# Earlier start of the first expert's up-projection: DVE shares the row preparation, and the PE schedule tables are re-cut for experts 0 and 1

A Trainium2 kernel in raw Bass, reviewed for correctness before it was run.

## The reference

~~~python
import numpy as np
import jax
import jax.numpy as jnp
def _softmax(x, axis=-1):
    return jax.nn.softmax(x, axis=axis)
def _gelu(x):
    return jax.nn.gelu(x, approximate=True)
def _silu(x):
    return jax.nn.silu(x)
def _sigmoid(x):
    return jax.nn.sigmoid(x)
def _layernorm(x, axis=-1, eps=1e-05):
    m = jnp.mean(x, axis=axis, keepdims=True)
    v = jnp.var(x, axis=axis, keepdims=True)
    return (x - m) / jnp.sqrt(v + eps)
def _scatter_add(tgt, idx, src, axis=0):
    return tgt.at[idx].add(src)
def _segment_sum(src, seg, n):
    return jax.ops.segment_sum(src, seg, n)
kernel_name = 'mk_xattn_ffn_d1_seqx_r4_a3f61a'
def setup_inputs(seed: int=0):
    np.random.seed(seed)
    _w = jnp.asarray
    def _rec_inputs():
        import jax
        import jax.numpy as jnp
        _rk = jax.random.key(seed)
        x = -0.0002928 + 1 * jax.random.normal(jax.random.fold_in(_rk, 1), (2, 1024, 256), jnp.float32)
        _lenS = 1024 - jax.random.randint(jax.random.fold_in(_rk, 7), (2,), 0, max(1, 1024 // 4) + 1, jnp.int32)
        _lenS2 = 64 - jax.random.randint(jax.random.fold_in(_rk, 8), (2,), 0, max(1, 64 // 4) + 1, jnp.int32)
        _ctx_1024P = jax.random.normal(jax.random.fold_in(_rk, 11), (2, 16, 256), jnp.float32)
        _ctx_1024c = jax.random.dirichlet(jax.random.fold_in(_rk, 511), 0.3 * jnp.ones((16,), jnp.float32), (2, 64))
        _ctx_1024t = jnp.einsum('bsk,bkd->bsd', _ctx_1024c, _ctx_1024P)
        _ctx_1024t = _ctx_1024t * jax.lax.rsqrt(jnp.mean(jnp.square(_ctx_1024t)) + 1e-12) * 0.953939
        ctx_1024 = -1.39393e-06 + 0.999914 * (_ctx_1024t + 0.3 * jax.random.normal(jax.random.fold_in(_rk, 611), (2, 64, 256), jnp.float32))
        return (x, ctx_1024)
    x, ctx_1024 = _rec_inputs()
    def _L0_xattn_setup():
        import jax, jax.numpy as jnp
        import numpy as np
        B, S, C = (2, 512, 256)
        H, D = (16, 64)
        key = jax.random.key(seed)
        ks = jax.random.split(key, 8)
        scale_in = 1.0 / np.sqrt(C)
        scale_hd = 1.0 / np.sqrt(H * D)
        return {'inputs_q': jax.random.normal(ks[0], (B, S, C), jnp.float32), 'inputs_kv': jax.random.normal(ks[1], (B, S, C), jnp.float32), 'is_training': 0, 'Wq': jax.random.normal(ks[2], (C, H, D), jnp.float32) * scale_in, 'Wk': jax.random.normal(ks[3], (C, H, D), jnp.float32) * scale_in, 'Wv': jax.random.normal(ks[4], (C, H, D), jnp.float32) * scale_in, 'Wth1': jax.random.normal(ks[5], (H, H), jnp.float32) / np.sqrt(H), 'Wth2': jax.random.normal(ks[6], (H, H), jnp.float32) / np.sqrt(H), 'Wo': jax.random.normal(ks[7], (H, D, C), jnp.float32) * scale_hd}
    _L0_xattn_all = _L0_xattn_setup()
    _L0_xattn_in = {k: v for k, v in _L0_xattn_all.items() if k in ('Wq', 'Wk', 'Wv', 'Wth1', 'Wth2', 'Wo')}
    del _L0_xattn_all
    def _L0_ffn_setup():
        import jax, jax.numpy as jnp
        import numpy as np
        LN_EPS = 1e-05
        def layer_norm(x, g, b):
            mu = jnp.mean(x, axis=-1, keepdims=True)
            var = jnp.var(x, axis=-1, keepdims=True)
            return (x - mu) / jnp.sqrt(var + LN_EPS) * g + b
        def balanced_assignment(scores):
            T, E = scores.shape
            C = T // E
            taken = jnp.zeros((T,), dtype=bool)
            parts = []
            for e in range(E):
                s = jnp.where(taken, -jnp.inf, scores[:, e])
                _, idx = jax.lax.top_k(s, C)
                parts.append(idx)
                taken = taken.at[idx].set(True)
            return jnp.concatenate(parts)
        key = jax.random.key(seed)
        ks = jax.random.split(key, 4)
        B, S, D, F, E = (4, 512, 256, 1024, 8)
        return {'x': jax.random.normal(ks[0], (B, S, D), dtype=jnp.float32), 'centroids': jax.random.normal(ks[1], (E, D), dtype=jnp.float32) * 0.1, 'ln_g': jnp.ones((D,), dtype=jnp.float32), 'ln_b': jnp.zeros((D,), dtype=jnp.float32), 'w1': jax.random.normal(ks[2], (E, D, F), dtype=jnp.float32) * 0.02, 'b1': jnp.zeros((E, F), dtype=jnp.float32), 'w2': jax.random.normal(ks[3], (E, F, D), dtype=jnp.float32) * 0.02, 'b2': jnp.zeros((E, D), dtype=jnp.float32)}
    _L0_ffn_all = _L0_ffn_setup()
    _L0_ffn_in = {k: v for k, v in _L0_ffn_all.items() if k in ('centroids', 'ln_g', 'ln_b', 'w1', 'b1', 'w2', 'b2')}
    del _L0_ffn_all
    return {'x': x, 'ctx_1024': ctx_1024, 'L0_xattn_Wq': _L0_xattn_in['Wq'], 'L0_xattn_Wk': _L0_xattn_in['Wk'], 'L0_xattn_Wv': _L0_xattn_in['Wv'], 'L0_xattn_Wth1': _L0_xattn_in['Wth1'], 'L0_xattn_Wth2': _L0_xattn_in['Wth2'], 'L0_xattn_Wo': _L0_xattn_in['Wo'], 'L0_ffn_centroids': _L0_ffn_in['centroids'], 'L0_ffn_ln_g': _L0_ffn_in['ln_g'], 'L0_ffn_ln_b': _L0_ffn_in['ln_b'], 'L0_ffn_w1': _L0_ffn_in['w1'], 'L0_ffn_b1': _L0_ffn_in['b1'], 'L0_ffn_w2': _L0_ffn_in['w2'], 'L0_ffn_b2': _L0_ffn_in['b2']}
def reference(x, ctx_1024, L0_xattn_Wq, L0_xattn_Wk, L0_xattn_Wv, L0_xattn_Wth1, L0_xattn_Wth2, L0_xattn_Wo, L0_ffn_centroids, L0_ffn_ln_g, L0_ffn_ln_b, L0_ffn_w1, L0_ffn_b1, L0_ffn_w2, L0_ffn_b2):
    import jax
    import jax.numpy as jnp
    def _L0_xattn_ref(inputs_q, inputs_kv, is_training, Wq, Wk, Wv, Wth1, Wth2, Wo):
        import jax, jax.numpy as jnp
        import numpy as np
        B, S, C = (2, 512, 256)
        H, D = (16, 64)
        q = jnp.einsum('bqc,chd->bqhd', inputs_q, Wq) / jnp.sqrt(jnp.asarray(D, inputs_q.dtype))
        k = jnp.einsum('bkc,chd->bkhd', inputs_kv, Wk)
        v = jnp.einsum('bkc,chd->bkhd', inputs_kv, Wv)
        attn = jnp.einsum('bqhd,bkhd->bhqk', q, k)
        attn = jnp.einsum('bhqk,hi->biqk', attn, Wth1)
        attn = jax.nn.softmax(attn, axis=-1)
        attn = jnp.einsum('bhqk,hi->biqk', attn, Wth2)
        out = jnp.einsum('bhqk,bkhd->bqhd', attn, v)
        return jnp.einsum('bqhd,hdc->bqc', out, Wo)
    def _L0_ffn_ref(x, centroids, ln_g, ln_b, w1, b1, w2, b2):
        import jax, jax.numpy as jnp
        import numpy as np
        LN_EPS = 1e-05
        def layer_norm(x, g, b):
            mu = jnp.mean(x, axis=-1, keepdims=True)
            var = jnp.var(x, axis=-1, keepdims=True)
            return (x - mu) / jnp.sqrt(var + LN_EPS) * g + b
        def balanced_assignment(scores):
            T, E = scores.shape
            C = T // E
            taken = jnp.zeros((T,), dtype=bool)
            parts = []
            for e in range(E):
                s = jnp.where(taken, -jnp.inf, scores[:, e])
                _, idx = jax.lax.top_k(s, C)
                parts.append(idx)
                taken = taken.at[idx].set(True)
            return jnp.concatenate(parts)
        D = x.shape[-1]
        feat = x.reshape(-1, D)
        T = feat.shape[0]
        E = centroids.shape[0]
        C = T // E
        norm = layer_norm(feat, ln_g, ln_b)
        scores = jax.lax.stop_gradient(norm @ centroids.T)
        sort_by_expert = balanced_assignment(scores)
        routed = feat[sort_by_expert].reshape(E, C, D)
        h = layer_norm(routed, ln_g, ln_b)
        h = jax.nn.gelu(jnp.einsum('ecd,edf->ecf', h, w1) + b1[:, None, :])
        h = jnp.einsum('ecf,efd->ecd', h, w2) + b2[:, None, :]
        out = routed + h
        inv = jnp.zeros((T,), dtype=jnp.int32).at[sort_by_expert].set(jnp.arange(T, dtype=jnp.int32))
        return out.reshape(T, D)[inv].reshape(x.shape)
    x = x + _L0_xattn_ref(_layernorm(x, axis=-1), ctx_1024, 0, L0_xattn_Wq, L0_xattn_Wk, L0_xattn_Wv, L0_xattn_Wth1, L0_xattn_Wth2, L0_xattn_Wo)
    x = x + _L0_ffn_ref(_layernorm(x, axis=-1), L0_ffn_centroids, L0_ffn_ln_g, L0_ffn_ln_b, L0_ffn_w1, L0_ffn_b1, L0_ffn_w2, L0_ffn_b2)
    return x
_drawn_inputs = setup_inputs
def setup_inputs(seed=0):
    import zlib
    import numpy as np
    out = dict(_drawn_inputs(seed))
    spreads = {'L0_ffn_ln_g': (1.0, 0.2),
     'L0_ffn_ln_b': (0.0, 0.8),
     'L0_ffn_b1': (0.0, 0.466),
     'L0_ffn_b2': (0.0, 0.1)}
    factors = {}
    for name, (base, spread) in spreads.items():
        noise = np.random.default_rng([zlib.crc32(name.encode()), seed]).standard_normal(out[name].shape)
        drawn = base * np.exp(spread * noise) if base else spread * noise
        out[name] = jnp.asarray(drawn.astype(out[name].dtype))
    for name, factor in factors.items():
        out[name] = (out[name] * factor).astype(out[name].dtype)
    return out
~~~

## The kernel before

This version passed the check below.

Parts that the change does not touch are left out, as marked.

~~~python
import concourse.bass as bass
from concourse import mybir
from contextlib import ExitStack
P = 128
B, Q, C = 2, 1024, 256
K, H, D = 64, 16, 64
T = B * Q // P
CC = C // P
HD = H * D
K8 = 8
KG = K // K8
GROUPS = B * KG
COLS = H * K
E, F = 8, 1024
FC = F // P
CAP = B * Q // E
ST = CAP // P
ROUNDS, BITS = 8, 4
NT = 2 ** BITS
NS = P // NT
T2 = T // NS
DIRECT = 2
FIRST = 2 ** (DIRECT * BITS)
GB = 4
BASE = 2.0 ** 23
BASE_BITS = 0x4B000000
LO = 16
EPS = 1e-5
WARM, BUSY = 12, 3
TAKEN = -3.0e38
C_ID, C_TRI, C_I8, C_IOTA, C_TOK, C_SM, C_EX, C_W, C_OH, C_END = 0, 128, 256, 264, 280, 296, 312, 440, 568, 584
V_ONE, V_PEN, V_MPRE, V_SLT, V_SLOT, V_SHL = 64, 96, 112, 128, 144, 160
A_TOT, A_RANK, A_CAND, A_BITS, A_NEG, A_SHI = 256, 288, 336, 338, 340, 342
def build(nc, x, xT, ctxT, wqT, wk, wv, wo, wth1, wth2T, centT, gb, w1, b1, w2, b2, consts, iconsts, digits, out):
    f32, f32r, bf16, i32 = mybir.dt.float32, mybir.dt.float32r, mybir.dt.bfloat16, mybir.dt.int32
    ALU, ACT, AX = mybir.AluOpType, mybir.ActivationFunctionType, mybir.AxisListType
    ds = bass.ds
    rows_dram = nc.dram_tensor("rows_scratch", (B * Q, 2 * C), f32, kind="Internal").ap()
    with ExitStack() as top:
        def sb(name, shape, dt=f32, ctx=top):
            return ctx.enter_context(nc.sbuf_tensor(name, shape, dt))
        def sem(name):
            return top.enter_context(nc.semaphore(name))
        pair = [top.enter_context(nc.psum_tensor(f"pair{i}", [P, 1024], f32)) for i in range(4)]
# ... lines 45 to 72 left out
        G = sb("G", [P, GB, ST, 2 * C])
# ... lines 74 to 86 left out
        S = sb("S", [P, E, T])
        M = sb("M", [P, NT, T])
# ... lines 89 to 92 left out
        GE = sb("GE", [P, 2 * T], bf16)
        INC = sb("INC", [P, 2 * T], bf16)
        SEL = sb("SEL", [P, T])
# ... lines 96 to 100 left out
        SLT = sb("SLT", [P, T])
# ... lines 102 to 108 left out
        with ExitStack() as prep:
            wrep = sb("wrep", [P, 2, H], f32, prep)
            mix = sb("mix", [P, 2, H, K8], f32, prep)
            AB = sb("AB", [P, 2, CC, GROUPS, H, K8], f32, prep)
# ... lines 113 to 119 left out
            ABT = sb("ABT", [P, 2, GROUPS, C], f32, prep)
# ... lines 121 to 140 left out
        s_ln, s_yn, s_res = sem("ln_steps"), sem("yn_made"), sem("residual_made")
        s_row = [sem("row_stored_even"), sem("row_stored_odd")]
        s_yT, s_yTs, s_scp, s_sc = sem("yn_transposed"), sem("ynT_copied"), sem("scores_in_psum"), sem("scores_made")
        r_m, r_tr, r_cnt, r_tot = sem("masked_scores"), sem("scores_spread"), sem("counted"), sem("totals_made")
        r_j, r_int, r_neg, r_bits, r_cand = (sem("r_" + n) for n in ("sum", "sum_int", "neg", "bits", "cand"))
        r_ge, r_inc, r_rank, r_sel = sem("r_ge"), sem("r_inc"), sem("r_rank"), sem("r_sel")
        r_slt, r_slot, r_hl, r_pen1, r_pen, r_mpre = (sem("r_" + n) for n in ("slt", "slot", "hl", "pen1", "pen", "mpre"))
        r_loh, r_hoh, r_htk, r_init = sem("r_loh"), sem("r_hoh"), sem("r_htk"), sem("r_init")
        r_R, r_Rt, r_Rx, r_Rxm = sem("r_R"), sem("r_Rt"), sem("r_Rx"), sem("r_Rxm")
        r_idx = sem("r_idx")
        r_hist, r_hist0, r_first, r_firstj, r_firsts, r_atl = (sem("r_" + n) for n in ("hist", "hist_cleared", "first_totals", "first_sum", "first_state", "at_least"))
        e_w1 = [sem("w1_even"), sem("w1_odd")]
        e_w1h, e_w1l = sem("w1_high"), sem("w1_rest")
        e_w2 = [sem("w2_even"), sem("w2_odd")]
        e_g = [sem(f"gathered{i}") for i in range(GB * ST)]
        e_gT, e_yT, e_yl, e_h, e_hs = sem("rows_transposed"), sem("rowsT_copied"), sem("rowsT_rest"), sem("hidden_in_psum"), sem("hidden_made")
        e_o, e_rb, e_fin = sem("expert_out"), sem("residual_bias"), sem("rows_final")
        e_out = [sem(f"rows_scattered{i}") for i in range(GB * ST)]
        block = top.enter_context(nc.Block())
        def wait(eng, s, val):
            if isinstance(val, int) and val <= 0:
                return
            eng.wait_ge(s, val)
        def wait_alone(eng, s, val):
            wait(eng, s, val)
            if not isinstance(val, int):
                eng.nop(nofuse=True)
        def steps(eng, first, loop_from, loop_to, last, step):
            for i in range(first, loop_from):
                step(i, i % 2)
            with eng.Fori(loop_from, loop_to - 1, 2) as i:
                step(i, loop_from % 2)
                step(i + 1, 1 - loop_from % 2)
            for i in range(loop_to, last):
                step(i, i % 2)
        def live(t, n=T):
            return not isinstance(t, int) or 0 <= t < n
        def first_part(e):
            return 6 if e == 0 else 4
        def searches(k):
            return 0 <= k < E - 1
        def par(t, u, lag):
            return (u - lag) % 2
        A_FIRST, A_LOOP, A_LOOP_END, A_LAST = -1, 5, 15, T + 4
        DRAIN = T
        SLOTS = E + 3
        W1_PARTS = 4
        def is_last(t):
            return isinstance(t, int) and t == T - 1
        def probs_bank(t, g):
            return bank[g] if is_last(t) else bank[4 + g]
        def attn_bank(t):
            return bank[2] if is_last(t) else bank[6]
        def score_bank(t):
            return bank[3] if is_last(t) else bank[7]
        def count_bytes(eng, t):
            return eng.scalar_tensor_tensor(hist[:], dig[:, 0, :], S[:, 0, ds(t, 1)], hist[:], ALU.is_le, ALU.add)
# ... lines 198 to 205 left out
        MIXED, LATE, FILLS = 36, 44, 52
        MIXED_BANK = (4, 5, 6, 7, 2, 3, 4, 5, 6, 7, 4, 5, 4, 5, 6, 7)
# ... lines 208 to 244 left out
        def _(sp):
# ... lines 246 to 256 left out
            sp.dma_start(cent[:], centT.rearrange("(c p) e -> p c e", p=P)).then_inc(s_in["small"], 16)
            sp.dma_start(gbs[:], gb.rearrange("p (a c) -> p a c", a=2)).then_inc(s_in["small"], 16)
            sp.dma_start(b1s[:], b1).then_inc(s_in["small"], 16)
            sp.dma_start(dig[:], digits.unsqueeze(0).to_broadcast([P, 2, FIRST])).then_inc(s_in["dig"], 16)
# ... lines 261 to 279 left out
            for e in range(2, E):
                v = e % 2
                if e + 1 < E:
                    load_w1(e + 1)
                sp.wait_ge(e_o, ST * (e - 1))
                sp.dma_start(w2s[:, v], w2[e].rearrange("(c p) f -> p c f", p=P)).then_inc(e_w2[v], 16)
        @block.gpsimd
        def _(pool):
# ... lines 288 to 302 left out
            def first_bytes(t):
                wait(pool, s_sc, t + 1)
                wait_alone(pool, r_hist, t)
                nc.gpsimd.tensor_tensor(first_score[:], S[:, 0, ds(t, 1)], one[:], ALU.mult).then_inc(r_atl, 1)
                wait_alone(pool, r_atl, 2 * t + 1)
                nc.gpsimd.tensor_scalar(atleast[:], dig[:, 0, :], first_score[:], 1.0, ALU.is_le, ALU.mult).then_inc(r_atl, 1)
                wait_alone(pool, r_atl, 2 * t + 2)
                nc.gpsimd.tensor_tensor(hist[:], hist[:], atleast[:], ALU.add).then_inc(r_hist, 1)
            def second_norm(t, v):
                col = [sc[:, v, n:n + 1] for n in range(7)]
# ... lines 313 to 317 left out
                n = 5 * t
                nc.gpsimd.tensor_scalar(col[0], var, 1.0, EPS, ALU.mult, ALU.add).then_inc(s_ln, 1)
                nc.gpsimd.tensor_scalar(col[1], var, 1.0 + EPS, EPS * EPS, ALU.mult, ALU.add).then_inc(s_ln, 1)
                wait_alone(pool, s_ln, n + 2)
                nc.gpsimd.tensor_tensor(sc[:, v, 2:4], sc[:, v, 0:2], mhalf[:, 0:2], ALU.pow).then_inc(s_ln, 1)
                wait_alone(pool, s_ln, n + 3)
                nc.gpsimd.tensor_scalar(sc[:, v, 4:6], sc[:, v, 2:4], m, -1.0, ALU.mult, ALU.mult).then_inc(s_ln, 1)
                nc.gpsimd.tensor_scalar(col[6], col[2], 1.0, 1.0, ALU.mult, ALU.add).then_inc(s_ln, 1)
            def attn(s, u):
                t = s + 1
                if live(t):
# ... lines 329 to 331 left out
                    nc.gpsimd.tensor_tensor(xTp[:, 1, v, :].rearrange("p (c n) -> p c n", c=CC), xTs[:, :, ds(t * P, P)],
                                            xTp[:, 0, v, :].bitcast(f32).rearrange("p (c n) -> p c n", c=CC),
                                            ALU.subtract).then_inc(s_xTs, 1)
                if isinstance(s, int) and s in (-1, 0):
                    x_root(s + 1)
# ... lines 337 to 360 left out
            def token_rows(e):
                pool.wait_ge(r_hoh, e + 1)
                if e > 0:
                    pool.wait_ge(r_R, e)
                nc.gpsimd.tensor_tensor(Htk[:], Hoh[:], tok.unsqueeze(2).to_broadcast([P, T, LO]), ALU.mult).then_inc(r_htk, 1)
            def gather(e):
                b = e % GB
                pool.wait_ge(r_idx, e + 1)
                for a in range(ST):
                    if e >= GB:
                        pool.wait_ge(e_out[ST * b + a], 16 * (e // GB))
                    pool.indirect_dma_start(
                        out=G[:, b, a, :], out_offset=None, in_=rows_dram,
                        in_offset=bass.IndirectOffsetOnAxis(ap=idx[:, e, a:a + 1], axis=0),
                    ).then_inc(e_g[ST * b + a], 16)
            def w1_rest(e, v, part):
                if part == 0:
                    pool.wait_ge(e_w1h, e + 1)
                c, half = part // 2, slice(part % 2 * F // 2, (part % 2 + 1) * F // 2)
                nc.gpsimd.tensor_tensor(w1p[:, 1, v, c, half], w1s[:, v, c, half], w1p[:, 0, v, c, half].bitcast(f32),
                                        ALU.subtract).then_inc(e_w1l, 1)
            def y_rest(e, v):
                for c in range(CC):
                    pool.wait_ge(e_yT, 4 * e + 2 * c + 2)
                    nc.gpsimd.tensor_tensor(yT[:, 1, v, c, :], yF[:, c, :], yT[:, 0, v, c, :].bitcast(f32),
                                            ALU.subtract).then_inc(e_yl, 1)
            def bias(e):
                b = e % GB
                for a in range(ST):
                    pool.wait_ge(e_g[ST * b + a], 16 * (e // GB + 1))
                    nc.gpsimd.tensor_tensor(G[:, b, a, C:], G[:, b, a, C:], b2s[:, e, :], ALU.add).then_inc(e_rb, 1)
            def scatter(e):
                b = e % GB
                for a in range(ST):
                    pool.wait_ge(e_fin, ST * e + a + 1)
                    pool.indirect_dma_start(
                        out=out, out_offset=bass.IndirectOffsetOnAxis(ap=idx[:, e, a:a + 1], axis=0),
                        in_=G[:, b, a, C:], in_offset=None).then_inc(e_out[ST * b + a], 16)
            for k in range(SLOTS):
                e = k - 1
                if k == 0:
                    for part in range(W1_PARTS):
                        w1_rest(0, 0, part)
                if 0 <= e < E:
                    v = e % 2
                    token_rows(e)
                    if e > 0:
                        w1_rest(e, v, 0)
                    gather(e)
                    if e > 0:
                        for part in range(1, W1_PARTS):
                            w1_rest(e, v, part)
                    y_rest(e, v)
                    bias(e)
                if 0 <= k - 3 < E:
                    scatter(k - 3)
            for i in range(GB * ST):
                pool.wait_ge(e_out[i], 16 * E // GB)
        @block.scalar
        def _(act):
            def mixed_high(f):
                act.wait_ge(s_fill, f + 1)
                nc.scalar.activation(mixed(f, 0), fill_bank(f)[:], ACT.Copy).then_inc(s_evA, 1)
            def x_high(t, v):
                nc.scalar.activation(xTp[:, 0, v, :].rearrange("p (c n) -> p c n", c=CC), xTs[:, :, ds(t * P, P)],
                                     ACT.Copy).then_inc(s_xTh, 1)
            def centre(h):
                act.wait_ge(s_wm, 2 * h + 2)
                for j in (4 * h + 2, 4 * h + 3):
                    nc.scalar.activation(wqT_s[:, j, :], wqT_s[:, j, :], ACT.Identity, bias=wneg[:, j:j + 1]).then_inc(s_wcA, 1)
            for f in range(LATE):
                if f == 2:
# ... lines 433 to 443 left out
                elif f % 2 == 0:
                    act.wait_ge(s_fill, f + 1)
                    copy_fill(f, lambda to, src, scale: nc.scalar.activation(to, src, ACT.Copy, scale=scale)).then_inc(s_evA, 1)
            def exponential(t, v):
                wait(act, s_sub, t + 1)
# ... lines 449 to 465 left out
            def attn(s, u):
# ... lines 467 to 471 left out
                if live(t):
                    if isinstance(s, int) and s in (1, 4):
                        act.wait_ge(s_r1, 1 if s == 1 else 2)
                    exponential(t, par(t, u, 1))
                t = s - 2
# ... lines 477 to 500 left out
            x1T_copy(T - 2, (T - 2) % 2)
            x1T_copy(T - 1, (T - 1) % 2)
            store_rows(T - 2, (T - 2) % 2)
            store_rows(T - 1, (T - 1) % 2)
            def w1_high(e, v):
                act.wait_ge(e_w1[v], 16 * (e // 2 + 1))
                if e >= 2:
                    act.wait_ge(e_h, FC // 2 * (e - 1))
                nc.scalar.activation(w1p[:, 0, v], w1s[:, v], ACT.Copy).then_inc(e_w1h, 1)
            def rows(e, v):
                act.wait_ge(e_gT, ST * (e + 1))
                if e > 0:
                    act.wait_ge(e_yl, CC * e)
                if e >= 2:
                    act.wait_ge(e_h, FC // 2 * (e - 1))
                for c in range(CC):
                    for to in (yF[:, c, :], yT[:, 0, v, c, :]):
                        nc.scalar.activation(to, bank[0][:, c * CAP:(c + 1) * CAP], ACT.Identity,
                                             scale=gbs[:, 0, c:c + 1], bias=gbs[:, 1, c:c + 1]).then_inc(e_yT, 1)
            def hidden(e, v, g):
                act.wait_ge(e_h, FC // 2 * e + g + 1)
                if e >= 2 and g == 0:
                    act.wait_ge(e_o, ST * (e - 1))
                for h in range(2):
                    f = 2 * g + h
                    nc.scalar.activation(hT[:, v, f, :], bank[1 + g % 2][:, h * CAP:(h + 1) * CAP], ACT.Gelu_apprx_tanh,
                                         bias=b1s[:, e * FC + f:e * FC + f + 1]).then_inc(e_hs, 1)
            act.wait_ge(s_in["small"], 64)
            act.wait_ge(s_sc, T)
            for v in range(2):
                act.wait_ge(s_row[v], 16 * T // 2)
            for k in range(SLOTS):
                e, u = k - 2, k - 1
# ... lines 534 to 550 left out
        def _(dve):
            nc.vector.memset(ones_b[:], 1.0).then_inc(s_ones, 1)
            def mixed_rest(f):
                dve.wait_ge(s_evA, MIXED // 2 + f - MIXED + 1)
                nc.vector.tensor_tensor(mixed(f, 1), fill_bank(f)[:], mixed(f, 0).bitcast(f32), ALU.subtract).then_inc(s_evD, 1)
            def centre(h):
                q = slice(4 * h, 4 * h + 4)
                dve.wait_ge(s_in[f"wq{h}"], 16)
                nc.vector.tensor_reduce(wneg[:, q], wqT_s[:, q, :], AX.X, ALU.add).then_inc(s_wm, 1)
                dve.wait_ge(s_wm, 2 * h + 1)
                nc.vector.tensor_scalar(wneg[:, q], wneg[:, q], -1.0 / C, None, ALU.mult).then_inc(s_wm, 1)
                dve.wait_ge(s_wm, 2 * h + 2)
                for j in (4 * h, 4 * h + 1):
                    nc.vector.tensor_scalar(wqT_s[:, j, :], wqT_s[:, j, :], wneg[:, j:j + 1], None, ALU.add).then_inc(s_wcD, 1)
            def x_stats(t):
                dve.wait_ge(s_in["x"], 16)
                nc.vector.bn_stats(bst[:, t, :], xs[:, t, :]).then_inc(s_bn1, 1)
            def x_variance(h):
# ... lines 569 to 572 left out
                half = slice(h * T // 2, (h + 1) * T // 2)
                nc.vector.tensor_scalar(r1[:, half], mv1[:, half, 1], EPS, None, ALU.add).then_inc(s_ve1, 1)
            for f in range(LATE):
                if f >= MIXED:
                    mixed_rest(f)
                elif f % 2 == 1:
                    dve.wait_ge(s_fill, f + 1)
                    copy_fill(f, lambda to, src, scale: nc.vector.tensor_scalar(to, src, scale, None, ALU.mult)).then_inc(s_evD, 1)
                if f == 1:
                    centre(0)
                    centre(1)
                if f == 5:
                    dve.wait_ge(s_in["cst"], 16)
                    dve.wait_ge(s_in["rep"], 16 * 2 * K8)
                    for o in range(2):
                        nc.vector.tensor_tensor(mix[:, o], wrep[:, o, :].unsqueeze(2).to_broadcast([P, H, K8]),
                                                cst[:, C_I8:C_I8 + K8].unsqueeze(1).to_broadcast([P, H, K8]),
                                                ALU.mult).then_inc(s_mix, 1)
                    nc.vector.tensor_copy(tri_b[:], cst[:, C_TRI:C_TRI + P]).then_inc(s_mix, 1)
                    nc.vector.tensor_copy(oh_b[:], cst[:, C_OH:C_OH + NT]).then_inc(s_mix, 1)
# ... lines 593 to 599 left out
            def x1_add(t, v):
# ... lines 601 to 604 left out
                nc.vector.tensor_tensor(x1[:, v, :], attn_bank(t)[:, 0:C],
                                        xs[:, ds(t, 1), :].rearrange("p t c -> p (t c)"), ALU.add).then_inc(s_x1, 1)
            def score(t, v):
                wait(dve, s_ln, 5 * t + 3)
                wait(dve, s_scp, t + 1)
                nc.vector.scalar_tensor_tensor(S[:, :, ds(t, 1)].rearrange("p e t -> p (e t)"), score_bank(t)[:, C:C + E],
                                               sc[:, v, 3:4], bcent[:], ALU.mult, ALU.add).then_inc(s_sc, 1)
            def x1_stats(t, v):
                wait(dve, s_x1, t + 1)
# ... lines 614 to 618 left out
            def probs_sum(t, v):
                wait(dve, s_exp, t + 1)
                nc.vector.tensor_reduce(sm[:, v, :], pr[:, v, :].rearrange("p (g i k) -> p i g k", g=KG, i=H),
                                        AX.XY, ALU.add).then_inc(s_sum, 1)
            def probs_recip(t, v):
                wait(dve, s_sum, t + 1)
                wait(dve, s_pn, t - 1)
                nc.vector.reciprocal(rs[:, v, :], sm[:, v, :]).then_inc(s_rc, 1)
            def probs_rest(t, v, g):
                q = slice(g * 512, (g + 1) * 512)
                wait(dve, s_pTh, 2 * t + g + 1)
                nc.vector.tensor_tensor(pT[:, 1, v, q], probs_bank(t, g)[:], pT[:, 0, v, q].bitcast(f32),
                                        ALU.subtract).then_inc(s_pTs, 1)
            def attn(s, u):
                t = s - 3
# ... lines 634 to 657 left out
                if live(t):
                    v = par(t, u, 0)
                    wait(dve, s_lg, t + 1)
                    nc.vector.tensor_reduce(mx[:, v, :], pair[v][:].rearrange("p (g i k) -> p i g k", i=H, k=K8),
                                            AX.XY, ALU.max).then_inc(s_mx, 1)
                    wait(dve, s_mx, t + 1)
                    wait(dve, s_pT, 2 * (t - 1))
                    nc.vector.tensor_tensor(pr[:, v, :].rearrange("p (g i k) -> p g i k", i=H, k=K8),
                                            pair[v][:].rearrange("p (g i k) -> p g i k", i=H, k=K8),
                                            mx[:, v, :].unsqueeze(1).unsqueeze(3).to_broadcast([P, KG, H, K8]),
                                            ALU.subtract).then_inc(s_sub, 1)
                for f in late(s):
                    mixed_rest(f)
                if isinstance(s, int) and s == 1:
                    dve.wait_ge(s_in["small"], 64)
                    for c in range(CC):
                        nc.vector.tensor_scalar(gcen0[:, c, :], cent[:, c, :], gbs[:, 0, c:c + 1], None,
                                                ALU.mult).then_inc(s_gc, 1)
                if isinstance(s, int) and s == 2:
                    dve.wait_ge(s_gm, 2)
                    for c in range(CC):
                        nc.vector.tensor_tensor(gcent[:, c, :], gcen0[:, c, :], bank[7][:, C:C + E],
                                                ALU.subtract).then_inc(s_cent, 1)
                    nc.vector.tensor_copy(bcent[:], bank[7][:, C + E:C + 2 * E]).then_inc(s_cent, 1)
            steps(dve, A_FIRST, A_LOOP, A_LOOP_END, DRAIN, attn)
# ... lines 683 to 714 left out
            def first_two():
                dve.wait_ge(r_first, 1)
                nc.vector.scalar_tensor_tensor(ok1[:], bank[5][:, 0:FIRST], float(CAP), dig[:, 1, :],
                                               ALU.is_ge, ALU.mult, accum_out=acc[:, 1:2]).then_inc(r_firstj, 1)
                dve.wait_ge(r_firstj, 1)
                nc.vector.tensor_copy(state(0, A_SHI + 1), acc[:, 1:2]).then_inc(r_firsts, 1)
                nc.vector.tensor_scalar(state(0, A_NEG), ok1[:, FIRST // 2:FIRST // 2 + 1], 0.0, -1.0, ALU.is_ge,
                                        ALU.mult).then_inc(r_firsts, 1)
                dve.wait_ge(r_firsts, 2)
                nc.vector.tensor_scalar(state(0, A_CAND), ics[:, DIRECT:DIRECT + 1], state(0, A_NEG), state(0, A_SHI + 1),
# ... lines 725 to 746 left out
            def narrow(k, r):
                n = ROUNDS * k + r - DIRECT
                dve.wait_ge(r_tot, n + 1)
                nc.vector.scalar_tensor_tensor(ok[:], search_bank(k)[:, A_TOT:A_TOT + NT], float(CAP), step_w[:, r, :],
                                               ALU.is_ge, ALU.mult, accum_out=acc[:, r % 2:r % 2 + 1]).then_inc(r_j, 1)
                dve.wait_ge(r_j, n + 1)
                if r < DIRECT:
                    nc.vector.tensor_copy(state(k, A_SHI + r), acc[:, r:r + 1]).then_inc(r_int, 1)
                if r == 0:
                    nc.vector.tensor_scalar(state(k, A_NEG), ok[:, NT // 2:NT // 2 + 1], 0.0, -1.0, ALU.is_ge,
                                            ALU.mult).then_inc(r_neg, 1)
                    dve.wait_ge(r_neg, k)
                else:
# ... lines 760 to 764 left out
            def final(e, a):
                b = e % GB
                dve.wait_ge(e_o, ST * e + a + 1)
                dve.wait_ge(e_rb, ST * e + a + 1)
                nc.vector.tensor_tensor(G[:, b, a, C:], bank[4 + a][:, 0:C], G[:, b, a, C:], ALU.add).then_inc(e_fin, 1)
            def select(k):
                if searches(k):
# ... lines 772 to 780 left out
                dve.wait_ge(r_ge, 2 * k + 2)
                nc.vector.tensor_tensor_scan(INC[:], ones_v, GE[:], 0.0, ALU.mult, ALU.add).then_inc(r_inc, 1)
                if k > 0:
                    dve.wait_ge(r_pen, k)
                nc.vector.scalar_tensor_tensor(pen, GE[:, 0:T], TAKEN, pen, ALU.mult, ALU.add).then_inc(r_pen1, 1)
                dve.wait_ge(r_pen1, k + 1)
                if k + 1 < E:
                    nc.vector.tensor_tensor(Mpre, S[:, k + 1, :], pen, ALU.add).then_inc(r_mpre, 1)
                rank = search_bank(k)[:, A_RANK:A_RANK + 2 * T]
                dve.wait_ge(r_rank, k + 1)
                nc.vector.scalar_tensor_tensor(SEL[:], rank[:, T:], float(CAP), GE[:, T:], ALU.is_lt, ALU.mult).then_inc(r_sel, 1)
                dve.wait_ge(r_sel, k + 1)
                if k + 1 < E:
                    dve.wait_ge(r_mpre, k + 1)
                    nc.vector.scalar_tensor_tensor(M[:], SEL[:].unsqueeze(1).to_broadcast([P, NT, T]), TAKEN,
                                                   Mpre.unsqueeze(1).to_broadcast([P, NT, T]), ALU.mult, ALU.add).then_inc(r_m, 1)
                nc.vector.scalar_tensor_tensor(slt_v, rank[:, 0:T], 1.0, GE[:, 0:T], ALU.add, ALU.mult).then_inc(r_slt, 1)
                nc.vector.scalar_tensor_tensor(SLT[:], rank[:, T:], 1.0, SEL[:], ALU.add, ALU.mult).then_inc(r_slt, 1)
            def slots(k):
                dve.wait_ge(r_slt, 2 * k + 2)
                nc.vector.scalar_tensor_tensor(slot, slt_v, -1.0, SLT[:], ALU.add, ALU.add).then_inc(r_slot, 1)
                nc.vector.scalar_tensor_tensor(pen, SEL[:], TAKEN, pen, ALU.mult, ALU.add).then_inc(r_pen, 1)
            def halves(k):
                dve.wait_ge(r_slot, k + 1)
                nc.vector.tensor_scalar(shl[1], slot, 4, None, ALU.arith_shift_right).then_inc(r_hl, 1)
                nc.vector.tensor_scalar(shl[0], slot, 15, None, ALU.bitwise_and).then_inc(r_hl, 1)
            def one_hot(k, half, to, s):
                if k > 0:
                    dve.wait_ge(r_R, k)
                dve.wait_ge(r_hl, 2 * k + 2)
                nc.vector.tensor_tensor(to[:], iota.unsqueeze(1).to_broadcast([P, T, LO]),
                                        shl[half].unsqueeze(2).to_broadcast([P, T, LO]), ALU.is_equal).then_inc(s, 1)
            def indices(k):
                dve.wait_ge(r_Rx, k + 1)
                nc.vector.tensor_tensor(Rx[:], bank[3][:, 32:32 + LO], smask, ALU.mult).then_inc(r_Rxm, 1)
                dve.wait_ge(r_Rxm, k + 1)
                with nc.allow_low_precision(reason="whole numbers below 2048"):
                    nc.vector.tensor_reduce(idx[:, k, :], Rx[:].rearrange("p (a b) -> p a b", a=ST), AX.X,
                                            ALU.add).then_inc(r_idx, 1)
            nc.vector.tensor_copy(M[:], S[:, 0, :].unsqueeze(1).to_broadcast([P, NT, T])).then_inc(r_m, 1)
            dve.wait_ge(r_init, 3)
            first_two()
            for k in range(SLOTS):
                u = k - 1
                if 0 <= u < E:
                    slots(u)
                    halves(u)
                    one_hot(u, 1, Hoh, r_hoh)
                for r in range(ROUNDS):
                    counted = searches(k) and not (k == 0 and r < DIRECT)
                    if counted:
                        compare(k, r)
                        if k == 0 and r == DIRECT:
                            first_bits()
                        elif r > 0:
                            keep(k, r - 1)
                    if r == 0 and 0 <= u < E:
                        one_hot(u, 0, Loh, r_loh)
                    if r == 1 and 0 <= u < E:
                        indices(u)
                    if r == 2 and 0 <= k - 3 < E:
                        final(k - 3, 1)
                    if r == 3 and k == E - 1:
                        select(k)
                    if r == 5 and 0 <= k - 2 < E:
                        final(k - 2, 0)
                    if counted:
                        narrow(k, r)
                if searches(k):
                    select(k)
        @block.tensor
        def _(pe):
            def mm(out_, l, r, start, stop):
                return nc.tensor.matmul(out_, l, r, start=start, stop=stop)
            def mm3(out_, l, r, start, stop):
                mm(out_, l(0), r(0), start, False)
# ... lines 857 to 890 left out
            for side in range(2):
                for g in range(8):
                    wait_copied(pe, max(f - 8, 11 + 8 * side))
                    for h in range(2):
                        for c in range(CC):
# ... lines 896 to 900 left out
            def mixed_fill(f):
                side, g = mixed_side(f)
                wait_copied(pe, max(bank_before(f), 27 + 8 * side))
                mix_s = mix[:, side].rearrange("p h k -> p (h k)")
                if side == 0:
# ... lines 906 to 1036 left out
                mm(rank, tri_b[:], GE[:], True, False)
                pe.wait_ge(r_inc, k + 1)
                mm(rank, ones_b[:, 0:P], INC[:], False, True).then_inc(r_rank, 1)
            def tokens(k):
                pe.wait_ge(r_htk, k + 1)
                pe.wait_ge(r_loh, k + 1)
                for t in range(T):
                    last = mm(bank[3][0:LO, 0:LO], Loh[:, t, :], Htk[:, t, :], t == 0, t == T - 1)
                last.then_inc(r_R, 1)
            def spread(k):
                pe.wait_ge(r_Rt, k + 1)
                mm(bank[3][:, 32:32 + LO], exp_r[:], Rt[:], True, True).then_inc(r_Rx, 1)
            def rows(e, a):
                b = e % GB
                if e > 0 and a == 0:
                    pe.wait_ge(e_yT, 4 * e)
                pe.wait_ge(e_g[ST * b + a], 16 * (e // GB + 1))
                for c in range(CC):
                    last = nc.tensor.transpose(bank[0][:, c * CAP + a * P:c * CAP + (a + 1) * P],
                                               G[:, b, a, c * P:(c + 1) * P], ident)
                last.then_inc(e_gT, 1)
            def keep_busy():
                for _ in range(BUSY):
                    mm(bank[1][:], ones_b[:, 0:P], ones_b[:], True, True)
            def up(e, f):
                v, g, q = e % 2, f // 2, f % 2
                if f == 0:
                    pe.wait_ge(e_w1l, W1_PARTS * (e + 1))
                if q == 0:
                    if g >= 2:
                        pe.wait_ge(e_hs, FC * e + 2 * (g - 1))
                    elif e > 0:
                        pe.wait_ge(e_hs, FC * (e - 1) + 2 * (g + 3))
                for c in range(CC):
                    if f == 0:
                        pe.wait_ge(e_yl, CC * e + c + 1)
                    last = mm3(bank[1 + g % 2][:, q * CAP:(q + 1) * CAP], lambda i: w1p[:, i, v, c, f * P:(f + 1) * P],
                               lambda i: yT[:, i, v, c, :], c == 0, c == CC - 1)
                if q == 1:
                    last.then_inc(e_h, 1)
            def down(e, n):
                v, a, f = e % 2, n // FC, n % FC
                if n == 0:
                    pe.wait_ge(e_w2[v], 16 * (e // 2 + 1))
                if f == 0 and e > 0:
                    pe.wait_ge(e_fin, ST * (e - 1) + a + 1)
                if a == 0:
                    pe.wait_ge(e_hs, FC * e + f + 1)
                last = mm(bank[4 + a][:, 0:C], hT[:, v, f, a * P:(a + 1) * P], w2s[:, v, f, :], f == 0, f == FC - 1)
                if f == FC - 1:
                    last.then_inc(e_o, 1)
            UP_FIRST = ({7: (0, 2), 8: (2, 4), 9: (4, 6)}, {8: (0, 2), 9: (2, 4)})
            UP_REST = ({0: (6, 8)}, {0: (4, 6), 1: (6, 8)})
            DOWN = ({1: (0, 2), 2: (2, 4), 3: (4, 7), 4: (7, 9), 5: (9, 12), 6: (12, 14), 7: (14, 16)},
                    {2: (0, 3), 3: (3, 6), 4: (6, 9), 5: (9, 12), 6: (12, 14), 7: (14, 16)})
            def expert_part(k, gap):
                e, later = k - 2, min(max(k - 2, 0), 1)
                if 0 <= e < E:
                    for f in range(*UP_REST[later].get(gap, (0, 0))):
                        up(e, f)
                        list_of_tokens(k, gap, f % 2)
                    for n in range(*DOWN[later].get(gap, (0, 0))):
                        down(e, n)
                        if gap == 1:
                            list_of_tokens(k, gap, n % 2)
                u, later = k - 1, min(max(k - 1, 0), 1)
                if 0 <= u < E:
                    for f in range(*UP_FIRST[later].get(gap, (0, 0))):
                        up(u, f)
            def list_of_tokens(k, gap, half):
                u = k - 1
                if gap == 1 and 0 <= u < E:
                    if half == 0:
                        tokens(u)
                    else:
                        spread(u)
            first_totals()
            spread_scores(0)
            for k in range(SLOTS):
                u = k - 1
                for r in range(ROUNDS):
                    expert_part(k, r)
                    if k == 1 and r == 1:
                        tokens(u)
                        spread(u)
                    if searches(k) and not (k == 0 and r < DIRECT):
                        total(k, r)
                    if 0 <= u < E:
                        if r in (4, 5):
                            rows(u, r - 4)
                    if k == 1 and 2 <= r <= 6:
                        keep_busy()
                    if r == 3 and k == E - 1:
                        ranks(k)
                expert_part(k, 8)
                if searches(k):
                    ranks(k)
                expert_part(k, 9)
                if searches(k + 1):
                    spread_scores(k + 1)
_NAMES = ["x", "xT", "ctxT", "wqT", "wk", "wv", "wo", "wth1", "wth2T", "centT", "gb", "w1", "b1", "w2", "b2", "consts", "iconsts", "digits"]
def kernel(**inputs):
    import numpy as np
    import concourse.bacc as bacc
    from concourse import mybir as mb
    from concourse.bass_utils import run_bass_kernel_spmd as run
# ... lines 1143 to 1197 left out
    args = [nc.dram_tensor(n + "_dram", arrays[n + "_dram"].shape, mb.dt.from_np(arrays[n + "_dram"].dtype),
                           kind="ExternalInput").ap() for n in _NAMES]
    out = nc.dram_tensor("out_dram", (B * Q, C), mb.dt.float32, kind="ExternalOutput").ap()
# ... lines 1201 to 1204 left out
~~~

## The change

The change shortens the first expert's critical path, when no earlier expert's matmuls fill the tensor engine. Both row transposes of expert 0 go into round 4, with the second column half in `bank[4]`. DVE scales and splits that half while ACT handles the first half, and DVE also takes over the `yT` remainders from GpSimd. The up-projection of expert 0 then starts one gap earlier and finishes inside slot 1, so the down-projection and expert 1 get their own schedule rows.

~~~diff
--- before.py
+++ after.py
@@ -152,8 +152,9 @@
         e_w1 = [sem("w1_even"), sem("w1_odd")]
         e_w1h, e_w1l = sem("w1_high"), sem("w1_rest")
         e_w2 = [sem("w2_even"), sem("w2_odd")]
         e_g = [sem(f"gathered{i}") for i in range(GB * ST)]
+        e_yD = sem("first_rowsT_dve")
         e_gT, e_yT, e_yl, e_h, e_hs = sem("rows_transposed"), sem("rowsT_copied"), sem("rowsT_rest"), sem("hidden_in_psum"), sem("hidden_made")
         e_o, e_rb, e_fin = sem("expert_out"), sem("residual_bias"), sem("rows_final")
         e_out = [sem(f"rows_scattered{i}") for i in range(GB * ST)]
         block = top.enter_context(nc.Block())
@@ -175,11 +176,13 @@
                 step(i, i % 2)
         def live(t, n=T):
             return not isinstance(t, int) or 0 <= t < n
         def first_part(e):
-            return 6 if e == 0 else 4
+            return {0: 8, 1: 6}.get(e, 4)
         def searches(k):
             return 0 <= k < E - 1
+        def rows_bank(e, c):
+            return bank[4] if e == 0 and c == 1 else bank[0]
         def par(t, u, lag):
             return (u - lag) % 2
         A_FIRST, A_LOOP, A_LOOP_END, A_LAST = -1, 5, 15, T + 4
         DRAIN = T
@@ -380,9 +383,9 @@
                 nc.gpsimd.tensor_tensor(w1p[:, 1, v, c, half], w1s[:, v, c, half], w1p[:, 0, v, c, half].bitcast(f32),
                                         ALU.subtract).then_inc(e_w1l, 1)
             def y_rest(e, v):
                 for c in range(CC):
-                    pool.wait_ge(e_yT, 4 * e + 2 * c + 2)
+                    pool.wait_ge(e_yT, 4 * e + 2 * c)
                     nc.gpsimd.tensor_tensor(yT[:, 1, v, c, :], yF[:, c, :], yT[:, 0, v, c, :].bitcast(f32),
                                             ALU.subtract).then_inc(e_yl, 1)
             def bias(e):
                 b = e % GB
@@ -409,9 +412,10 @@
                     gather(e)
                     if e > 0:
                         for part in range(1, W1_PARTS):
                             w1_rest(e, v, part)
-                    y_rest(e, v)
+                    if e > 0:
+                        y_rest(e, v)
                     bias(e)
                 if 0 <= k - 3 < E:
                     scatter(k - 3)
             for i in range(GB * ST):
@@ -512,11 +516,11 @@
                 if e > 0:
                     act.wait_ge(e_yl, CC * e)
                 if e >= 2:
                     act.wait_ge(e_h, FC // 2 * (e - 1))
-                for c in range(CC):
+                for c in range(CC if e > 0 else 1):
                     for to in (yF[:, c, :], yT[:, 0, v, c, :]):
-                        nc.scalar.activation(to, bank[0][:, c * CAP:(c + 1) * CAP], ACT.Identity,
+                        nc.scalar.activation(to, rows_bank(e, c)[:, c * CAP:(c + 1) * CAP], ACT.Identity,
                                              scale=gbs[:, 0, c:c + 1], bias=gbs[:, 1, c:c + 1]).then_inc(e_yT, 1)
             def hidden(e, v, g):
                 act.wait_ge(e_h, FC // 2 * e + g + 1)
                 if e >= 2 and g == 0:
@@ -816,8 +820,22 @@
                 dve.wait_ge(r_Rxm, k + 1)
                 with nc.allow_low_precision(reason="whole numbers below 2048"):
                     nc.vector.tensor_reduce(idx[:, k, :], Rx[:].rearrange("p (a b) -> p a b", a=ST), AX.X,
                                             ALU.add).then_inc(r_idx, 1)
+            def first_rows():
+                c = 1
+                dve.wait_ge(e_gT, ST)
+                nc.vector.tensor_scalar(yF[:, c, :], rows_bank(0, c)[:, c * CAP:(c + 1) * CAP], gbs[:, 0, c:c + 1],
+                                        gbs[:, 1, c:c + 1], ALU.mult, ALU.add).then_inc(e_yD, 1)
+                dve.wait_ge(e_yD, 1)
+                nc.vector.tensor_copy(yT[:, 0, 0, c, :], yF[:, c, :]).then_inc(e_yD, 1)
+                dve.wait_ge(e_yD, 2)
+                nc.vector.tensor_tensor(yT[:, 1, 0, c, :], yF[:, c, :], yT[:, 0, 0, c, :].bitcast(f32),
+                                        ALU.subtract).then_inc(e_yl, 1)
+                c = 0
+                dve.wait_ge(e_yT, 2)
+                nc.vector.tensor_tensor(yT[:, 1, 0, c, :], yF[:, c, :], yT[:, 0, 0, c, :].bitcast(f32),
+                                        ALU.subtract).then_inc(e_yl, 1)
             nc.vector.tensor_copy(M[:], S[:, 0, :].unsqueeze(1).to_broadcast([P, NT, T])).then_inc(r_m, 1)
             dve.wait_ge(r_init, 3)
             first_two()
             for k in range(SLOTS):
@@ -837,8 +855,10 @@
                     if r == 0 and 0 <= u < E:
                         one_hot(u, 0, Loh, r_loh)
                     if r == 1 and 0 <= u < E:
                         indices(u)
+                    if r == 5 and u == 0:
+                        first_rows()
                     if r == 2 and 0 <= k - 3 < E:
                         final(k - 3, 1)
                     if r == 3 and k == E - 1:
                         select(k)
@@ -1048,12 +1068,12 @@
                 mm(bank[3][:, 32:32 + LO], exp_r[:], Rt[:], True, True).then_inc(r_Rx, 1)
             def rows(e, a):
                 b = e % GB
                 if e > 0 and a == 0:
-                    pe.wait_ge(e_yT, 4 * e)
+                    pe.wait_ge(e_yT, 4 * e - 2)
                 pe.wait_ge(e_g[ST * b + a], 16 * (e // GB + 1))
                 for c in range(CC):
-                    last = nc.tensor.transpose(bank[0][:, c * CAP + a * P:c * CAP + (a + 1) * P],
+                    last = nc.tensor.transpose(rows_bank(e, c)[:, c * CAP + a * P:c * CAP + (a + 1) * P],
                                                G[:, b, a, c * P:(c + 1) * P], ident)
                 last.then_inc(e_gT, 1)
             def keep_busy():
                 for _ in range(BUSY):
@@ -1066,13 +1086,14 @@
                     if g >= 2:
                         pe.wait_ge(e_hs, FC * e + 2 * (g - 1))
                     elif e > 0:
                         pe.wait_ge(e_hs, FC * (e - 1) + 2 * (g + 3))
-                for c in range(CC):
+                for n in range(CC):
+                    c = n if e > 0 else CC - 1 - n
                     if f == 0:
-                        pe.wait_ge(e_yl, CC * e + c + 1)
+                        pe.wait_ge(e_yl, CC * e + n + 1)
                     last = mm3(bank[1 + g % 2][:, q * CAP:(q + 1) * CAP], lambda i: w1p[:, i, v, c, f * P:(f + 1) * P],
-                               lambda i: yT[:, i, v, c, :], c == 0, c == CC - 1)
+                               lambda i: yT[:, i, v, c, :], n == 0, n == CC - 1)
                 if q == 1:
                     last.then_inc(e_h, 1)
             def down(e, n):
                 v, a, f = e % 2, n // FC, n % FC
@@ -1084,23 +1105,24 @@
                     pe.wait_ge(e_hs, FC * e + f + 1)
                 last = mm(bank[4 + a][:, 0:C], hT[:, v, f, a * P:(a + 1) * P], w2s[:, v, f, :], f == 0, f == FC - 1)
                 if f == FC - 1:
                     last.then_inc(e_o, 1)
-            UP_FIRST = ({7: (0, 2), 8: (2, 4), 9: (4, 6)}, {8: (0, 2), 9: (2, 4)})
-            UP_REST = ({0: (6, 8)}, {0: (4, 6), 1: (6, 8)})
-            DOWN = ({1: (0, 2), 2: (2, 4), 3: (4, 7), 4: (7, 9), 5: (9, 12), 6: (12, 14), 7: (14, 16)},
+            UP_FIRST = ({6: (0, 2), 7: (2, 4), 8: (4, 6), 9: (6, 8)}, {8: (0, 3), 9: (3, 6)}, {8: (0, 2), 9: (2, 4)})
+            UP_REST = ({}, {0: (6, 8)}, {0: (4, 6), 1: (6, 8)})
+            DOWN = ({0: (0, 2), 1: (2, 4), 2: (4, 6), 3: (6, 8), 4: (8, 10), 5: (10, 12), 6: (12, 14), 7: (14, 16)},
+                    {1: (0, 2), 2: (2, 4), 3: (4, 7), 4: (7, 9), 5: (9, 12), 6: (12, 14), 7: (14, 16)},
                     {2: (0, 3), 3: (3, 6), 4: (6, 9), 5: (9, 12), 6: (12, 14), 7: (14, 16)})
             def expert_part(k, gap):
-                e, later = k - 2, min(max(k - 2, 0), 1)
+                e, later = k - 2, min(max(k - 2, 0), 2)
                 if 0 <= e < E:
                     for f in range(*UP_REST[later].get(gap, (0, 0))):
                         up(e, f)
                         list_of_tokens(k, gap, f % 2)
                     for n in range(*DOWN[later].get(gap, (0, 0))):
                         down(e, n)
                         if gap == 1:
                             list_of_tokens(k, gap, n % 2)
-                u, later = k - 1, min(max(k - 1, 0), 1)
+                u, later = k - 1, min(max(k - 1, 0), 2)
                 if 0 <= u < E:
                     for f in range(*UP_FIRST[later].get(gap, (0, 0))):
                         up(u, f)
             def list_of_tokens(k, gap, half):
@@ -1120,12 +1142,15 @@
                         tokens(u)
                         spread(u)
                     if searches(k) and not (k == 0 and r < DIRECT):
                         total(k, r)
-                    if 0 <= u < E:
+                    if u == 0 and r == 4:
+                        for a in range(ST):
+                            rows(u, a)
+                    if 0 < u < E:
                         if r in (4, 5):
                             rows(u, r - 4)
-                    if k == 1 and 2 <= r <= 6:
+                    if k == 1 and r in (2, 3, 5, 6):
                         keep_busy()
                     if r == 3 and k == E - 1:
                         ranks(k)
                 expert_part(k, 8)
~~~

## The check

The check is the build for the chip, then a run in the instruction-level simulator with its race detector on. The run must end, and the outputs must be finite and agree with the reference within bounds. The ways it can end:

A. it passes
B. a data race: two accesses to the same memory (SBUF, PSUM or DRAM) that nothing orders, a PSUM bank conflict among them
C. a semaphore race: a wait that different increments can meet, or an increment or clear that is not ordered with a wait and can change what the wait sees
D. deadlock or hang: instructions wait on each other for ever, whether the build finds the cycle, the simulator stops, or the run times out
E. NaN or inf turns up in an output or on the way
F. wrong values: finite, but they differ from the reference by more than the check allows
G. a read of memory that was never written or still holds another tile's data, or an access out of bounds
H. the build refuses the kernel: no space, an operand or instruction that the hardware rules do not allow, or a check of the builder such as low-precision accumulation
I. the chip stops the program with an error

## The review, before the run

**Semaphore `e_yT`.** Expert 0 now adds 2 (ACT, c = 0 only) and every later expert adds 4, so the total after expert e is 4e + 2. In `y_rest`, `4 * e + 2 * c` gives 4 and 6 for e = 1, which are exactly the two pairs. In `rows`, `4 * e - 2` gives 2 for e = 1 and 6 for e = 2. `first_rows` waits for 2. All match.

**Semaphore `e_yl`.** DVE adds 1 for c = 1, then 1 for c = 0. PE consumes in the same order with `c = n if e > 0 else CC - 1 - n`. Pool's first increment, for e = 1, follows ACT `rows(1)`, which waits `e_yl >= 2`. No two engines race on a count.

**`bank[4]` as transpose target.** It is written by PE in `rows(0, a)` and read by DVE after `e_gT >= 2`. The next writer is `down(0, 0)` in slot 2, on PE after `up(0, 0)` waited `e_yl >= 1`. That count follows `e_yD >= 2` and hence the DVE read. Safe. The search bank is out of view, but `down` already used banks 4 and 5 while searches ran.

**`yF`, `yT`.** In `yF` and in the high part of `yT`, ACT and DVE write different c. DVE's own read-after-write goes through `e_yD` 1 and 2. ACT `rows(1)` waits for `e_yl >= 2` before rewriting `yF`. Safe. DVE already waited for `gbs` at s = 1.

**Schedule tables.** Expert 0: ups 0–8 in gaps 6–9 of slot 1, downs 0–16 over gaps 0–7 of slot 2. Expert 1: 0–6, then 6–8. Later experts are unchanged. `first_part` of 8, 6, 4 agrees. `list_of_tokens` fires once per slot at gap 1: n = 2, 3 for k = 2; n = 0, 1 for k = 3; f = 6, 7 afterwards.

**Deadlock.** `first_rows` sits after `compare(1, 5)` and needs `rows(0)`, which PE issues in round 4 after `total(1, 4)`. `total(1, 5)` is issued before `up(0, 0)` blocks on `e_yl`. No cycle found.

**`bank[1]` in slot 1, the place that deserves the least trust.** `keep_busy` writes the whole bank: `mm(bank[1][:], ones_b[:, 0:P], ones_b[:], True, True)`, three times and with no wait. Formerly it ran in rounds 2–6 and the first `up` came at gap 7, so PE order made it harmless. Now `UP_FIRST[0]` begins at `6: (0, 2)`, while the new condition is `r in (2, 3, 5, 6)`.

Within one round, `expert_part(k, r)` comes first and `keep_busy()` near the end. The PE order at k = 1, r = 6 is therefore:
1. `up(0, 0)` and `up(0, 1)` fill `bank[1 + 0 % 2]`, columns 0–511, and `e_h` becomes 1.
2. `total(1, 6)` runs.
3. `keep_busy()` overwrites all 512 columns of the same bank.

ACT's `hidden(0, 0, 0)` waits for `e_h >= 1` and reads both halves of `bank[1]`. Its completion is signalled only by `e_hs`. PE next waits on `e_hs` in `up(0, 4)`, at gap 8. `total(1, 6)` waits on the DVE's counting, and nothing DVE does in slot 1 up to that count waits for ACT's hidden activations. The last ACT event in that chain is `e_yT >= 2`, which precedes the `up`.

So PE writes `bank[1]` while ACT may be reading it, with no ordering edge. The PSUM page of the Trainium skill says such an access by two engines to one bank and quadrant is a collision that the hardware does not arbitrate. If ACT is late, it reads sums of ones in place of the hidden layer, giving wrong finite values. The race detector should report it first, because the missing order does not depend on timing.

**Numerics.** `tensor_scalar` mult-add matches ACT Identity with scale and bias. The high and rest split is unchanged. Accumulation flags follow n, so the reversed order still opens and closes the group correctly.

Chances: A 4%, B 86%, C 2%, D 2%, E 1%, F 4%, G 0.5%, H 0.5%, I 0%.

Forecast: B

## The result

The version failed with a data race.

~~~text
PsumBankConflict: PSUM bank conflict (core 0): Activation READ(pair0) and the earlier PE WRITE(pair0) both use PSUM bank 1, partitions 0-31, and nothing orders them: the earlier instruction is PE instruction #1057 and engine Activation is only synchronized with PE instructions through #1053. Two engines may not access one 2048-byte PSUM bank within the same 32-partition quadrant at the same time, reads included and whether or not their bytes overlap (here partitions 0-127 on PE and 0-127 on Activation): the bank is one single-ported RAM per partition and the hardware does not arbitrate. On trn2 the NEFF runs to completion and NRT reports TRAINIUM_NC_ERROR_TYPE_PSUM_COLLISION (NRT_EXEC_COMPLETED_WITH_ERR, code 1004), a colliding read can return corrupted data and a colliding Activation or DVE write is mostly dropped; measured for every pairing of a PE write, an Activation read or write and a DVE read or write in one block, clean across quadrants and across banks. Order the two with a semaphore wait, or put them on different banks. (neuron-cc's scheduler fences such pairs, in a pass concourse does not run; Tile serializes the accesses to each PSUM bank.)
Prior Instruction I-3739 :  PE Matmult out=[dt.float32@pair0_set+512:[[1024, 128], [1, 512]]] in=[dt.bfloat16@ones_b_set:[[512, 128], [1, 512]], dt.bfloat16@ones_b_set:[[512, 128], [1, 128]]] start_tensor_calc=True stop_tensor_calc=True tile_size=(128, 128) tile_position=(0, 0) 
Current Instruction I-997 : ACT Activation wait:S[hidden_in_psum]>=1 out=[dt.float32@hT_set:[[4096, 128], [1, 256]]] in=[dt.float32@pair0_set+512:[[1024, 128], [1, 256]], dt.float32@b1s_set:[[64, 128], [1, 1]], 1, 0] func=ActivationFunctionType.Gelu_apprx_tanh  update:S[hidden_made]++1
~~~

## The repair

A later version passed the same check. Against the failing version:

~~~diff
--- before.py
+++ after.py
@@ -1143,19 +1143,19 @@
                         spread(u)
                     if searches(k) and not (k == 0 and r < DIRECT):
                         total(k, r)
                     if u == 0 and r == 4:
                         for a in range(ST):
                             rows(u, a)
                     if 0 < u < E:
                         if r in (4, 5):
                             rows(u, r - 4)
-                    if k == 1 and r in (2, 3, 5, 6):
+                    if k == 1 and r in (2, 3, 5):
                         keep_busy()
                     if r == 3 and k == E - 1:
                         ranks(k)
                 expert_part(k, 8)
                 if searches(k):
                     ranks(k)
                 expert_part(k, 9)
                 if searches(k + 1):
                     spread_scores(k + 1)
~~~

## Why

The fault is in the re-cut PE schedule for slot 1. `UP_FIRST` for expert 0 now begins at `6: (0, 2)`, while the filler matmuls still run under `if k == 1 and r in (2, 3, 5, 6):`. Both use `bank[1]`.

In one round of the PE loop, `expert_part(k, r)` comes first and `keep_busy()` near the end. At k = 1, r = 6 the PE order is as follows.

1. `up(0, 0)` and `up(0, 1)` have g = 0, so they write `bank[1 + g % 2]`, which is `bank[1]`. With `CAP` = 256, the two halves q = 0 and q = 1 fill all 512 columns.
2. The last matmul of `up(0, 1)` has q = 1 and executes `last.then_inc(e_h, 1)`, so `e_h` becomes 1.
3. `total(1, 6)` runs.
4. `keep_busy()` writes `bank[1][:]` with `start` set, `BUSY` = 3 times, with no wait.

On ACT, `hidden(0, 0, 0)` waits for `e_h >= 1` and then reads `bank[1]` twice. That wait orders it after the `up` matmuls and after nothing later. It signals its completion only through `e_hs`, and PE first waits on `e_hs` for this expert in `up(0, 4)`, where g = 2 gives a target of 2. `up(0, 4)` lies in gap 8, after the filler.

The report fits this exactly. The prior instruction is a matmul of `ones_b_set` against itself, writing 512 columns at `pair0_set+512`, which is a `keep_busy` matmul. The current one is the GELU with `wait:S[hidden_in_psum]>=1`, reading 256 columns from the same offset and bias column 0. That makes it `hidden(0, 0, 0)` at h = 0. ACT is known to be ordered through PE #1053, and the offending write is #1057. Instruction #1053 fits the matmul that raised `e_h`.

The earlier version ran the filler in rounds 2 to 6 and began `up` at gap 7. All filler matmuls therefore preceded `up(0, 0)` on PE. The change moved the up-projection's first use of the bank one gap earlier without moving the last filler.

The repair changes one condition to `r in (2, 3, 5)`. The last filler is then in round 5, before `expert_part(1, 6)`, so one engine's program order places every filler write ahead of `up(0, 0)`. After `up(0, 1)`, the next write to `bank[1]` in the printed code is `up(0, 4)`, which waits for `e_hs` to reach 2, and both GELU reads have finished by then. This cures the fault: the conflicting write is gone, and no check has been bypassed. The cost is three filler matmuls fewer, in a round where real matmuls now run.

The single-line repair also clears the rest of the change under this check. The `bank[4]` transposes, `first_rows`, the `e_yT` and `e_yl` counts, the reversed order of c in `up`, and the new `DOWN` rows are all unchanged in the version that passed.

The evidence does not settle which of the three filler matmuls #1057 is, because the body of `total` is left out. It also does not show what values the failing version would have produced.

## On a chip

Yes, it could do harm. The Trainium skill's PSUM page says the hardware does not arbitrate two engines on one bank and quadrant: the run ends with status 1004 and a colliding read can return wrong data. The code adds a second harm if ACT comes later still: the filler would have replaced the inputs of the first two of expert 0's eight hidden blocks by sums of 128 ones, giving finite wrong values (not run).

## The review in hindsight

The review named the fault and the letter. The deciding step was to lay out round 6 of slot 1 in PE order: `up(0, 0)` and `up(0, 1)`, then `total(1, 6)`, then `keep_busy()`. It then asked what could hold the last of these back until ACT had read the bank, and found that PE's first wait on `e_hs` comes only in `up(0, 4)`. The tool's two instructions are the pair it predicted.

It also saw why the earlier version was safe, with the first `up` at gap 7 and the filler ending in round 6. It ranked the race above wrong values on sound grounds, since the missing order does not depend on timing.

Its clearances of the new semaphore counts, of `bank[4]` and of the tables fit the later version, which passed with all of those lines unchanged.

## What to carry to other kernels

When a schedule table moves work to an earlier gap, list every other user of the same PSUM bank in the gaps now overlapped, including warm-up or filler matmuls whose results nobody reads. A throwaway write still occupies the bank, and it needs the same ordering against another engine's read as a real one. Program order on PE does not hold a later PE write back until another engine's read has finished: once a matmul has signalled a reader, the next write to the bank and quadrants being read must be ordered after the reader's completion.
